# A change to a kernel

A Trainium2 kernel in Tile for eight cores. Each change is traced through the code before it is run; then its result is given, and at the end why.

## The inputs

From the reference program:

~~~python
kernel_name = 'mk_audio_tower_d1_tok_audfeat768_r4_43c7cb'
~~~

The reference program's inputs, by name, type and shape, before any split over the cores:

~~~text
x: bfloat16 [64, 256, 192]
L0_tok_gamma: bfloat16 [192]
L0_tok_beta: bfloat16 [192]
L0_tok_w: bfloat16 [192]
L0_tok_b: bfloat16 [1]
L0_attn_w_key: bfloat16 [512, 192]
L0_attn_w_value: bfloat16 [512, 192]
L0_attn_w_query: bfloat16 [512, 192]
L0_attn_w_gate: bfloat16 [8, 192]
L0_attn_w_out: bfloat16 [192, 512]
L0_ffn_gate_w: bfloat16 [192, 16]
L0_ffn_gate_b: bfloat16 [16]
L0_ffn_bias: bfloat16 [16]
L0_ffn_Wu: bfloat16 [16, 192, 128]
L0_ffn_bu: bfloat16 [16, 128]
L0_ffn_Wg: bfloat16 [16, 192, 128]
L0_ffn_bg: bfloat16 [16, 128]
L0_ffn_Wd: bfloat16 [16, 128, 192]
L0_ffn_bd: bfloat16 [16, 192]
L0_ffn_sWu: bfloat16 [192, 128]
L0_ffn_sbu: bfloat16 [128]
L0_ffn_sWg: bfloat16 [192, 128]
L0_ffn_sbg: bfloat16 [128]
L0_ffn_sWd: bfloat16 [128, 192]
L0_ffn_sbd: bfloat16 [192]
~~~

## The kernel

This version passes the check below.

~~~python
import contextlib
import ml_dtypes
import numpy as np
import concourse.bass as bass
import concourse.tile as tile
from concourse import mybir
F32 = mybir.dt.float32
I32 = mybir.dt.int32
BF = mybir.dt.bfloat16
ALU = mybir.AluOpType
ACTF = mybir.ActivationFunctionType
AX = mybir.AxisListType
PE = mybir.EngineType.PE
SP = mybir.EngineType.SP
DVE = mybir.EngineType.DVE
ACT = mybir.EngineType.Activation
POOL = mybir.EngineType.Pool
NB, D, S = 8, 192, 179
NH, E, HID = 8, 16, 128
DECAY = 0.95
EPS = 1e-5
TINY = -1e-30
NC_ = 6
QC = 4 * S
LAST = S - 160
TN = [128] * 5 + [4 * LAST]
NG = 6
HALF = 7
def input_shard_spec():
    return {}
def _consts():
    p = np.arange(128)
    s = p % 32
    t32 = np.tile(np.arange(32), 4)
    t19 = np.tile(np.arange(LAST), 4)
    hi = np.zeros((128, D))
    hi[np.arange(64), 128 + np.arange(64)] = 1
    hi[64 + np.arange(64), np.arange(64)] = 1
    mask = np.zeros((128, 204))
    mask[:, :128] = np.where(t32[None, :] > s[:, None], DECAY ** t32[None, :], 0.0)
    mask[:, 128:] = np.where(t19[None, :] > s[:, None], DECAY ** t19[None, :], 0.0)
    j = np.arange(256)
    thr = [np.where(j[None, :] < (128 * t + p)[:, None], TINY, 0.0) for t in range(2)]
    hb = [("eye", np.eye(128)), ("thr0", thr[0]), ("thr1", thr[1]),
          ("iota", np.broadcast_to(np.arange(D)[None, :], (128, D)))]
    h2 = [("ihi", hi), ("d32", np.broadcast_to(DECAY ** t32[None, :], (128, 128))),
          ("d19", np.broadcast_to(DECAY ** t19[None, :], (128, 4 * LAST)))]
    f = [("mask", mask), ("cg", np.stack([DECAY ** (-0.5 * (32.0 * c + s + 1.0)) for c in range(NC_)], 1))]
    out = []
    for group, dt in ((hb, ml_dtypes.bfloat16), (h2, ml_dtypes.bfloat16), (f, np.float32)):
        off, cols = {}, 0
        for name, a in group:
            off[name] = (cols, cols + a.shape[1])
            cols += a.shape[1]
        out.append((np.concatenate([a for _, a in group], 1).astype(dt), off))
    code = np.ascontiguousarray(np.broadcast_to((15 - np.arange(E, dtype=np.int32))[None, :], (128, E)))
    return out, code
def kernel(tc: tile.TileContext, ins: dict, outs: list) -> None:
    nc = tc.nc
    V = nc.vector
    A = nc.scalar
    G = nc.gpsimd
    T = nc.tensor
    out = outs[0][:, :, :]
    ins = {k: v[tuple(slice(None) for _ in v.shape)] for k, v in ins.items()}
    x = ins["x"]
    ((c1, o1), (c2, o2), (c3, o3)), code = _consts()
    c1_d = nc.inline_tensor(c1, name="c1_d")
    c2_d = nc.inline_tensor(c2, name="c2_d")
    c3_d = nc.inline_tensor(c3, name="c3_d")
    code_d = nc.inline_tensor(code, name="code_d")
    wt_d = nc.dram_tensor("wt_d", [NG, E, 256], BF)
    with contextlib.ExitStack() as es:
        P1 = es.enter_context(tc.sbuf_pool(name="p1", bufs=1))
        W2 = es.enter_context(tc.sbuf_pool(name="w2", bufs=2))
        W3 = es.enter_context(tc.sbuf_pool(name="w3", bufs=3))
        W6 = es.enter_context(tc.sbuf_pool(name="w6", bufs=11))
        W5 = es.enter_context(tc.sbuf_pool(name="w5", bufs=5))
        W7 = es.enter_context(tc.sbuf_pool(name="w7", bufs=8))
        W4 = es.enter_context(tc.sbuf_pool(name="w4", bufs=4))
        PS = es.enter_context(tc.psum_pool(name="ps", bufs=1))
        def ps(tag, bufs, shape=(128, 512), dt=F32):
            return PS.tile(list(shape), dt, tag=tag, bufs=bufs, name=tag)
        def misc(shape=(128, 512), dt=F32):
            return ps("misc", 3, shape, dt)
        def ubank(shape=(128, 512), dt=F32):
            return ps("u", 2, shape, dt)
        def gbank(shape=(128, 512), dt=F32):
            return ps("g", 2, shape, dt)
        def ybank(shape=(128, 2, D), dt=F32):
            return ps("y", 1, shape, dt)
        x0 = P1.tile([128, 1, 2, 2 * D], BF, name="x0")
        xs = P1.tile([128, NB, 2, 2 * D], BF, name="xs")
        k1 = P1.tile([128, c1.shape[1]], BF, name="k1")
        k2 = P1.tile([128, c2.shape[1]], BF, name="k2")
        k3 = P1.tile([128, c3.shape[1]], F32, name="k3")
        cod = P1.tile([128, E], I32, name="cod")
        C1 = lambda n: k1[:, o1[n][0]:o1[n][1]]
        C2 = lambda n: k2[:, o2[n][0]:o2[n][1]]
        C3 = lambda n: k3[:, o3[n][0]:o3[n][1]]
        eye = C1("eye")
        gb_ = P1.tile([128, 3, D], BF, name="gb_")
        tb = P1.tile([128, 1], BF, name="tb")
        wk = P1.tile([128, 4, 256], BF, name="wk")
        wv = P1.tile([128, 4, 256], BF, name="wv")
        wq = P1.tile([128, 4, D], BF, name="wq")
        wo = P1.tile([128, 2, 512], BF, name="wo")
        wgr = P1.tile([8, 256], BF, name="wgr")
        NE = E + 1
        wul = P1.tile([128, NE, HID], BF, name="wul")
        wgl = P1.tile([128, NE, HID], BF, name="wgl")
        whi = P1.tile([128, NE, HID], BF, name="whi")
        wd = P1.tile([128, NE, D], BF, name="wd")
        brow = P1.tile([64, HID], BF, name="brow")
        bdt = P1.tile([128, D], BF, name="bdt")
        gwl = P1.tile([128, 2, E], BF, name="gwl")
        gbb = P1.tile([128, 2, E], BF, name="gbb")
        gbr = P1.tile([128, E], BF, name="gbr")
        ones = P1.tile([128, 128], BF, name="ones")
        wz = P1.tile([128, 256], BF, name="wz")
        mhalf = P1.tile([128, 2], F32, name="mhalf")
        dmy = P1.tile([128, 1], F32, name="dmy")
        lnT0 = P1.tile([128, 2, D], BF, name="lnT0")
        KV = P1.tile([128, NC_, 2, 2, 256], BF, name="KV")
        order = es.enter_context(contextlib.ExitStack())
        order.enter_context(tc.manual_schedule(engines={PE, DVE, ACT, POOL, SP}))
        V.memset(dmy[:], 0.0)
        V.memset(wgr[:], 0.0)
        V.memset(bdt[:], 0.0)
        V.memset(gwl[:], 0.0)
        V.memset(brow[:], 0.0)
        G.memset(ones[:], 1.0)
        G.memset(gbr[:], 0.0)
        V.memset(lnT0[:, :, S:D], 0.0)
        G.memset(wz[:], 0.0)
        G.memset(mhalf[:], -0.5)
        G.memset(wk[:, :, D:256], 0.0)
        G.memset(wv[:, :, D:256], 0.0)
        G.memset(KV[:, :, :, 0, D:256], 0.0)
        def bcast(nm, n=D):
            return ins[nm].unsqueeze(0).to_broadcast([128, n])
        q = nc.sync
        a_ = nc.scalar
        a_.dma_start(out=x0[:, 0, :, D:2 * D], in_=x[0].rearrange("(t p) d -> p t d", t=2))
        a_.dma_start(out=gb_[:, 0], in_=bcast("L0_tok_gamma"))
        a_.dma_start(out=gb_[:, 1], in_=bcast("L0_tok_w"))
        a_.dma_start(out=gb_[:, 2], in_=bcast("L0_tok_beta"))
        a_.dma_start(out=tb[:], in_=bcast("L0_tok_b", 1))
        A.activation(out=dmy[:], in_=dmy[:], func=ACTF.Silu)
        q.dma_start(out=k1[:], in_=c1_d[:, :])
        pid = nc.sync.partition_id()
        def load_x(b):
            q.dma_start(out=xs[:, b:b + 2, :, D:2 * D].rearrange("p b t d -> p (b t) d"),
                        in_=x[bass.ds(pid * NB + b, 2)].rearrange("b (t p) d -> p (b t) d", t=2))
        q.dma_start(out=wgr[:, 0:D], in_=ins["L0_attn_w_gate"][:, :])
        load_x(0)
        q.dma_start(out=wk[:, :, 0:D], in_=ins["L0_attn_w_key"].rearrange("(a p) d -> p a d", p=128))
        q.dma_start(out=wv[:, :, 0:D], in_=ins["L0_attn_w_value"].rearrange("(a p) d -> p a d", p=128))
        load_x(2)
        q.dma_start(out=wq[:], in_=ins["L0_attn_w_query"].rearrange("(a p) d -> p a d", p=128))
        q.dma_start(out=wo[:, 0], in_=ins["L0_attn_w_out"][0:128])
        q.dma_start(out=wo[0:64, 1], in_=ins["L0_attn_w_out"][128:192])
        q.dma_start(out=k3[:], in_=c3_d[:, :])
        q.dma_start(out=k2[:], in_=c2_d[:, :])
        load_x(4)
        load_x(6)
        q.dma_start(out=gwl[:, 0], in_=ins["L0_ffn_gate_w"][0:128])
        q.dma_start(out=gwl[0:64, 1], in_=ins["L0_ffn_gate_w"][128:192])
        q.dma_start(out=gbr[0:1], in_=ins["L0_ffn_gate_b"].unsqueeze(0))
        q.dma_start(out=gbb[:, 1], in_=bcast("L0_ffn_bias", E))
        q.dma_start(out=cod[:], in_=code_d[:, :])
        q.dma_start(out=brow[0:16], in_=ins["L0_ffn_bu"][:, :])
        q.dma_start(out=brow[16:17], in_=ins["L0_ffn_sbu"].unsqueeze(0))
        q.dma_start(out=brow[32:48], in_=ins["L0_ffn_bg"][:, :])
        q.dma_start(out=brow[48:49], in_=ins["L0_ffn_sbg"].unsqueeze(0))
        q.dma_start(out=bdt[0:16], in_=ins["L0_ffn_bd"][:, :])
        q.dma_start(out=bdt[16:17], in_=ins["L0_ffn_sbd"].unsqueeze(0))
        q.dma_start(out=wul[:, E], in_=ins["L0_ffn_sWu"][0:128])
        q.dma_start(out=wgl[:, E], in_=ins["L0_ffn_sWg"][0:128])
        q.dma_start(out=whi[0:64, E], in_=ins["L0_ffn_sWu"][128:192])
        q.dma_start(out=whi[64:128, E], in_=ins["L0_ffn_sWg"][128:192])
        q.dma_start(out=wd[:, E], in_=ins["L0_ffn_sWd"][:, :])
        for e0, e1 in ((0, 3), (3, E)):
            q.dma_start(out=wul[:, e0:e1], in_=ins["L0_ffn_Wu"][e0:e1, 0:128].rearrange("e d h -> d e h"))
            q.dma_start(out=wgl[:, e0:e1], in_=ins["L0_ffn_Wg"][e0:e1, 0:128].rearrange("e d h -> d e h"))
            q.dma_start(out=whi[0:64, e0:e1], in_=ins["L0_ffn_Wu"][e0:e1, 128:192].rearrange("e d h -> d e h"))
            q.dma_start(out=whi[64:128, e0:e1], in_=ins["L0_ffn_Wg"][e0:e1, 128:192].rearrange("e d h -> d e h"))
            q.dma_start(out=wd[:, e0:e1], in_=ins["L0_ffn_Wd"][e0:e1].rearrange("e h d -> h e d"))
        gw = P1.tile([128, D], F32, name="gw")
        cst = P1.tile([128, 1], F32, name="cst")
        junk0 = P1.tile([128, D], F32, name="junk0")
        eyef = P1.tile([128, 128], F32, name="eyef")
        def lnpart(xt, b, t):
            return xt[:, b, t, 0:D]
        def xpart(xt, b, t):
            return xt[:, b, t, D:2 * D]
        def blk3(xt, b, t, k):
            return xt[:, b, t, 128 * k:128 * k + 128]
        class Stats:
            def __init__(self, xt, b0, nb, nm):
                n2 = nb * 2
                self.xt, self.b0, self.nm = xt, b0, nm
                self.st = P1.tile([128, n2, 6], F32, name=nm + "st")
                self.mv = P1.tile([128, n2, 2], F32, name=nm + "mv")
                self.dc = P1.tile([128, n2], F32, name=nm + "dc")
                self.rs = P1.tile([128, n2], F32, name=nm + "rs")
                self.nmr = P1.tile([128, n2], F32, name=nm + "nmr")
                self.s1 = P1.tile([128, n2], F32, name=nm + "s1")
                self.sc = P1.tile([128, n2], F32, name=nm + "sc")
                self.rk = P1.tile([128, n2], F32, name=nm + "rk")
                self.oh = P1.tile([128, nb, 2, D], BF, name=nm + "oh")
                self.sb = {}
            def bn(self, b):
                for t in range(2):
                    V.bn_stats(out=self.st[:, 2 * b + t], in_=xpart(self.xt, self.b0 + b, t))
            def ag(self, b):
                c2 = slice(2 * b, 2 * b + 2)
                for t in range(2):
                    V.bn_aggr(out=self.mv[:, 2 * b + t], in_=self.st[:, 2 * b + t])
                V.tensor_scalar(out=self.rs[:, c2], in0=self.mv[:, c2, 1], scalar1=EPS, scalar2=None, op0=ALU.add)
                G.tensor_tensor(out=self.rs[:, c2], in0=self.rs[:, c2], in1=mhalf[:], op=ALU.pow)
            def dots(self, b, eng):
                for t in range(2):
                    i = 2 * b + t
                    j = W2.tile([128, D], BF, name="junk")
                    eng.scalar_tensor_tensor(out=j[:], in0=xpart(self.xt, self.b0 + b, t), scalar=self.mv[:, i, 0:1],
                                             in1=gw[:], op0=ALU.subtract, op1=ALU.mult, accum_out=self.dc[:, i:i + 1])
            def score(self, b):
                c2 = slice(2 * b, 2 * b + 2)
                V.tensor_tensor(out=self.s1[:, c2], in0=self.dc[:, c2], in1=self.rs[:, c2], op=ALU.mult)
                V.scalar_tensor_tensor(out=self.nmr[:, c2], in0=self.mv[:, c2, 0], scalar=-1.0, in1=self.rs[:, c2],
                                       op0=ALU.mult, op1=ALU.mult)
                V.tensor_scalar(out=self.sc[:, c2], in0=self.s1[:, c2], scalar1=cst[:], scalar2=None, op0=ALU.add)
            def pe(self, b):
                sb = self.sb[b] = misc((128, 256))
                for t in range(2):
                    i = b * 2 + t
                    T.matmul(sb[:, t * 128:(t + 1) * 128], lhsT=self.sc[:, i:i + 1].to_broadcast([128, 128]),
                             rhs=eyef[:], start=(t == 0), stop=True, skip_group_check=True)
            def ln(self, b, eng=None):
                for t in range(2):
                    i = b * 2 + t
                    o_, i_ = lnpart(self.xt, self.b0 + b, t), xpart(self.xt, self.b0 + b, t)
                    if eng is None:
                        A.activation(out=o_, in_=i_, func=ACTF.Identity, scale=self.rs[:, i:i + 1],
                                     bias=self.nmr[:, i:i + 1])
                    else:
                        eng.tensor_scalar(out=o_, in0=i_, scalar1=self.rs[:, i:i + 1], scalar2=self.nmr[:, i:i + 1],
                                          op0=ALU.mult, op1=ALU.add)
            def rank(self, b):
                for t in range(2):
                    i = b * 2 + t
                    j = W2.tile([128, 256], BF, name="junk2")
                    V.scalar_tensor_tensor(out=j[:], in0=self.sb[b][:], scalar=self.sc[:, i:i + 1], in1=C1("thr%d" % t),
                                           op0=ALU.subtract, op1=ALU.is_gt, accum_out=self.rk[:, i:i + 1])
            def hot(self, b, eng):
                for t in range(2):
                    i = b * 2 + t
                    eng.tensor_scalar(out=self.oh[:, b, t], in0=C1("iota"), scalar1=self.rk[:, i:i + 1], scalar2=None,
                                      op0=ALU.is_equal)
        mps = ybank()
        pa2 = misc()
        def warm(n):
            for _ in range(n):
                T.matmul(pa2[:, 0:256], lhsT=wz[:, 0:128], rhs=wz[:], start=True, stop=True)
        warm(27)
        z = Stats(x0, 0, 1, "z")
        o = Stats(xs, 0, 4, "o")
        w_ = Stats(xs, 4, 4, "w")
        z.bn(0)
        z.ag(0)
        V.tensor_copy(eyef[:], eye)
        wgT = misc((128, 16), BF)
        wgs = P1.tile([128, 16], BF, name="wgs")
        T.transpose(wgT[:, 0:8], wgr[:, 0:128], eye[0:8, 0:8])
        T.transpose(wgT[:, 8:16], wgr[:, 128:256], eye[0:8, 0:8])
        A.copy(wgs[:], wgT[:])
        wge = P1.tile([128, 16, 64], BF, name="wge")
        G.tensor_copy(wge[:], wgs[:].unsqueeze(2).to_broadcast([128, 16, 64]))
        V.tensor_tensor(out=gw[:], in0=gb_[:, 0], in1=gb_[:, 1], op=ALU.mult)
        z.dots(0, V)
        V.scalar_tensor_tensor(out=junk0[:], in0=gb_[:, 2], scalar=1.0, in1=gb_[:, 1], op0=ALU.mult, op1=ALU.mult,
                               accum_out=cst[:])
        V.tensor_tensor(out=cst[:], in0=cst[:], in1=tb[:], op=ALU.add)
        z.score(0)
        z.pe(0)
        z.ln(0, G)
        o.bn(0)
        z.rank(0)
        z.hot(0, V)
        o.ag(0)
        wT = {}
        def turn(nm, w):
            t_ = ubank((128, 2, 512), BF)
            for a in range(4):
                T.transpose(t_[:, 0, a * 128:(a + 1) * 128], w[:, a, 0:128], eye)
                T.transpose(t_[:, 1, a * 128:(a + 1) * 128], w[:, a, 128:256], eye)
            wT[nm] = P1.tile([128, 2, 512], BF, name="wT" + nm)
            A.copy(wT[nm][:], t_[:])
        turn("k", wk)
        turn("v", wv)
        warm(3)
        tp = misc((128, 2, D))
        for blk in range(2):
            for t in range(2):
                T.matmul(tp[:, blk], lhsT=blk3(x0, 0, t, blk), rhs=z.oh[:, 0, t], start=(blk == 0 and t == 0),
                         stop=(t == 1), skip_group_check=True)
        V.tensor_copy(lnT0[:, :, 0:S], tp[:, :, 0:S])
        woT = P1.tile([128, 4, D], BF, name="woT")
        def turn_out(a2):
            t_ = misc((128, 2, 256), BF)
            for a in range(2):
                aa = a2 * 2 + a
                T.transpose(t_[:, a, 0:128], wo[:, 0, aa * 128:(aa + 1) * 128], eye)
                T.transpose(t_[:, a, 128:192], wo[0:64, 1, aa * 128:(aa + 1) * 128], eye[0:64, 0:64])
            A.activation(out=woT[:, 2 * a2:2 * a2 + 2], in_=t_[:, :, 0:D], func=ACTF.Copy, scale=0.05)
        kT0 = P1.tile([128, 4, D], BF, name="kT0")
        vT0 = P1.tile([128, 4, D], BF, name="vT0")
        def kv0(a):
            kv = ubank((128, 2, D))
            zz = gbank((128, D))
            for blk in range(2):
                T.matmul(zz[:], lhsT=wge[:, 8 * blk + 2 * a:8 * blk + 2 * a + 2].rearrange("p a c -> p (a c)"),
                         rhs=lnT0[:, blk], start=(blk == 0), stop=(blk == 1))
            for i, nm in enumerate("kv"):
                for blk in range(2):
                    T.matmul(kv[:, i], lhsT=wT[nm][:, blk, a * 128:(a + 1) * 128], rhs=lnT0[:, blk],
                             start=(i == 0 and blk == 0), stop=(blk == 1), skip_group_check=True)
            th = W2.tile([128, D], F32, name="th0")
            A.activation(out=th[:], in_=zz[:], func=ACTF.Tanh, scale=0.5)
            A.copy(kT0[:, a], kv[:, 0])
            return lambda: V.scalar_tensor_tensor(out=vT0[:, a], in0=th[:], scalar=1.0, in1=kv[:, 1], op0=ALU.add,
                                                  op1=ALU.mult)
        o.dots(0, V)
        warm(6)
        v0 = kv0(0)
        v1 = kv0(1)
        warm(4)
        o.bn(1)
        o.score(0)
        o.pe(0)
        o.ln(0)
        o.ag(1)
        v0()
        v2 = kv0(2)
        o.dots(1, V)
        o.rank(0)
        o.hot(0, G)
        v1()
        warm(6)
        v3 = kv0(3)
        o.score(1)
        o.pe(1)
        turn_out(0)
        warm(4)
        turn_out(1)
        warm(5)
        o.ln(1)
        o.bn(2)
        o.ag(2)
        v2()
        o.dots(2, V)
        v3()
        o.rank(1)
        o.hot(1, G)
        o.score(2)
        o.pe(2)
        o.bn(3)
        o.ag(3)
        o.ln(2, G)
        o.dots(3, V)
        bias = P1.tile([128, 64], F32, name="bias")
        bmin = P1.tile([128, 1], F32, name="bmin")
        bpos = P1.tile([128, E], F32, name="bpos")
        KT = P1.tile([128, NC_, 2, 2, 128], BF, name="KT")
        Mb = P1.tile([128, NC_, 2, D], BF, name="Mb")
        def chunk(c):
            kvs = []
            for hb in range(2):
                kv = (ubank if hb else gbank)((128, 2 * D))
                kvs.append(kv)
                for h4 in range(4):
                    h = hb * 4 + h4
                    r0 = 64 * (h % 2)
                    for i, (l, r) in enumerate([(kT0, wq), (vT0, woT)]):
                        T.matmul(kv[32 * h4:32 * h4 + 32, i * D:(i + 1) * D],
                                 lhsT=l[r0:r0 + 64, h // 2, 32 * c:32 * c + 32], rhs=r[r0:r0 + 64, h // 2],
                                 start=(i == 0), stop=(i == 1), tile_position=(r0, 32 * h4), skip_group_check=True)
            yield
            for hb in range(2):
                A.activation(out=KV[:, c, hb, :, 0:D], in_=kvs[hb][:].rearrange("p (i d) -> p i d", i=2),
                             func=ACTF.Copy, scale=C3("cg")[:, c:c + 1])
            yield
            kt = misc((128, 2, 2, 128), BF)
            for hb in range(2):
                for blk in range(2):
                    T.transpose(kt[:, hb, blk], KV[:, c, hb, 0, 128 * blk:128 * blk + 128], eye)
            if c < NC_ - 1:
                for blk in range(2):
                    for hb in range(2):
                        T.matmul(mps[:, blk], lhsT=KV[:, c, hb, 0, 128 * blk:128 * blk + 128], rhs=KV[:, c, hb, 1, 0:D],
                                 start=(c == 0 and hb == 0 and blk == 0), stop=(hb == 1), skip_group_check=True)
            yield
            A.activation(out=KT[:, c], in_=kt[:], func=ACTF.Copy, scale=float(DECAY ** (32 * c)))
            if c < NC_ - 1:
                A.activation(out=Mb[:, c + 1], in_=mps[:], func=ACTF.Copy, scale=float(DECAY ** (32 * (c + 1))))
            yield
        xTs, xDs = {}, {}
        for g_ in range(NG):
            xTs[g_] = P1.tile([128, 3, 256 if g_ % 3 < 2 else QC - 512], BF, name="xT%d" % g_)
            xDs[g_] = P1.tile([128, 2, 256 if g_ % 3 < 2 else QC - 512], BF, name="xD%d" % g_)
        def gather_mm(qd, pa, k, b4):
            oh = (o, w_)[qd].oh
            for t in range(2):
                T.matmul(pa[:].rearrange("p (c b s) -> p c b s", c=4, b=4)[:, :, b4],
                         lhsT=blk3(xs, qd * 4 + b4, t, k), rhs=oh[:, b4, t, 0:128].rearrange("p (c s) -> p c s", c=4),
                         start=(b4 == 0 and t == 0), stop=(t == 1), skip_group_check=True)
        def decayed(g_, lo):
            n = 256 - lo
            G.tensor_tensor(out=xDs[g_][:, :, lo:256].rearrange("p k (c s) -> p k c s", s=128),
                            in0=xTs[g_][:, 0:2, lo:256].rearrange("p k (c s) -> p k c s", s=128),
                            in1=C2("d32").unsqueeze(1).unsqueeze(1).to_broadcast([128, 2, n // 128, 128]), op=ALU.mult)
        def gather_last(qd, k):
            pb = misc((128, QC - 512))
            oh = (o, w_)[qd].oh
            for b4 in range(4):
                for (a0, n0, n1) in ((b4 * 32, 128, 160), (128 + b4 * LAST, 160, S)):
                    for t in range(2):
                        T.matmul(pb[:, a0:a0 + n1 - n0], lhsT=blk3(xs, qd * 4 + b4, t, k), rhs=oh[:, b4, t, n0:n1],
                                 start=(b4 == 0 and t == 0 and n0 == 128), stop=(t == 1), skip_group_check=True)
            yield
            A.copy(xTs[3 * qd + 2][:, k], pb[:])
            if k < 2:
                G.tensor_tensor(out=xDs[3 * qd + 2][:, k, 0:128], in0=xTs[3 * qd + 2][:, k, 0:128], in1=C2("d32"),
                                op=ALU.mult)
                G.tensor_tensor(out=xDs[3 * qd + 2][:, k, 128:], in0=xTs[3 * qd + 2][:, k, 128:], in1=C2("d19"),
                                op=ALU.mult)
            yield
        def gather1():
            for k in range(3):
                pa = misc()
                for b4 in range(4):
                    gather_mm(1, pa, k, b4)
                yield
                for h in range(2):
                    A.copy(xTs[3 + h][:, k], pa[:, 256 * h:256 * h + 256])
                if k == 2:
                    decayed(3, 128)
                yield
            yield
            decayed(4, 0)
            yield
        grp = {}
        late2 = []
        late = []
        left = []
        mq = []
        def mic(n):
            for _ in range(min(n, len(mq))):
                mq.pop(0)()
        def flush():
            while late:
                late.pop(0)()
        wbfs = [P1.tile([128, 2, 128], BF, name="wbf%d" % i) for i in range(3)]
        for t_ in wbfs:
            G.memset(t_[:], 0.0)
            G.memset(t_[:, :, 16:17], 1.0)
        def front(gi):
            qd, g3 = divmod(gi, 3)
            xT, xD = xTs[gi], xDs[gi]
            ns = [TN[2 * g3], TN[2 * g3 + 1]]
            last = ns[1] != 128
            h1 = W5.tile([128, 2, D], F32, name="h1")
            xtT = W4.tile([128, 2, 256], BF, name="xtT")
            wbf = wbfs[gi % 3]
            mv2 = W2.tile([128, 2, 2], F32, name="mv2")
            st2 = W2.tile([128, 2, 6], F32, name="st2")
            rst = W2.tile([128, 2], F32, name="rst")
            xt = W2.tile([128, 2, 256], BF, name="xt")
            sp = misc((128, 2, 2, 128))
            for j in range(2):
                c = 2 * g3 + j
                for hb in range(2):
                    for blk in range(2):
                        T.matmul(sp[:, j, hb, 0:ns[j]], lhsT=KT[:, c, hb, blk], rhs=xT[:, blk, j * 128:j * 128 + ns[j]],
                                 start=(j == 0 and hb == 0 and blk == 0), stop=(blk == 1), skip_group_check=True)
            yield
            sT = W2.tile([128, 2, 2, 128], BF, name="sT")
            mk = C3("mask")
            if not last:
                V.tensor_tensor(out=sT[:].rearrange("p j h n -> p (j h) n"), in0=sp[:].rearrange("p j h n -> p (j h) n"),
                                in1=mk[:, 0:128].unsqueeze(1).to_broadcast([128, 4, 128]), op=ALU.mult)
            else:
                V.tensor_tensor(out=sT[:, 0], in0=sp[:, 0], in1=mk[:, 0:128].unsqueeze(1).to_broadcast([128, 2, 128]),
                                op=ALU.mult)
                V.tensor_tensor(out=sT[:, 1, :, 0:ns[1]], in0=sp[:, 1, :, 0:ns[1]],
                                in1=mk[:, 128:128 + ns[1]].unsqueeze(1).to_broadcast([128, 2, ns[1]]), op=ALU.mult)
            yield
            hp = misc((128, 2, D))
            for j in range(2):
                c, n = 2 * g3 + j, ns[j]
                cs = slice(j * 128, j * 128 + n)
                o_ = hp[0:n, j]
                mm = [(o_, xT[:, 1, cs], C2("ihi")), (hp[0:n, j, 0:128], xT[:, 0, cs], eye),
                      (hp[0:n, j, 64:192], xT[:, 2, cs], eye)]
                if c > 0:
                    mm += [(o_, xD[:, blk, cs], Mb[:, c, blk]) for blk in range(2)]
                mm += [(o_, sT[:, j, hb, 0:n], KV[:, c, hb, 1, 0:D]) for hb in range(2)]
                for i, (ot, l, r) in enumerate(mm):
                    T.matmul(ot, lhsT=l, rhs=r, start=(i == 0 and j == 0), stop=(i == len(mm) - 1), skip_group_check=True)
            yield
            if last:
                V.memset(mv2[:], 1.0)
                V.memset(h1[:, 1], 0.0)
            if last:
                A.copy(h1[:, 0], hp[:, 0])
                A.copy(h1[0:ns[1], 1], hp[0:ns[1], 1])
            else:
                A.copy(h1[:], hp[:])
            for j in range(2):
                V.bn_stats(out=st2[0:ns[j], j], in_=h1[0:ns[j], j])
            for j in range(2):
                V.bn_aggr(out=mv2[0:ns[j], j], in_=st2[0:ns[j], j])
            V.tensor_scalar(out=rst[:], in0=mv2[:, :, 1], scalar1=EPS, scalar2=None, op0=ALU.add)
            late2.append(lambda: G.tensor_tensor(out=rst[:], in0=rst[:], in1=mhalf[:], op=ALU.pow))
            if gi == 0:
                late2.pop()()
            yield
            yield
            nm2 = W2.tile([128, 2], F32, name="nm2")
            V.scalar_tensor_tensor(out=nm2[:], in0=mv2[:, :, 0], scalar=-1.0, in1=rst[:], op0=ALU.mult, op1=ALU.mult)
            yield
            yield
            for j in range(2):
                A.activation(out=xt[:, j, 0:D], in_=h1[:, j], func=ACTF.Identity, scale=rst[:, j:j + 1],
                             bias=nm2[:, j:j + 1])
            A.copy(xt[:, :, D:256], xt[:, :, 128:D])
            yield
            tp2 = misc((128, 2, 256), BF)
            for j in range(2):
                for blk in range(2):
                    T.transpose(tp2[:, blk, j * 128:(j + 1) * 128], xt[:, j, 128 * blk:128 * blk + 128], eye)
            yield
            A.copy(xtT[:], tp2[:])
            grp[gi] = dict(h1=h1, xtT=xtT, ns=ns, last=last)
            yield
            lgp = misc((128, 2, E))
            for j in range(2):
                for blk in range(2):
                    T.matmul(lgp[:, j], lhsT=xtT[:, blk, j * 128:(j + 1) * 128], rhs=gwl[:, blk],
                             start=(j == 0 and blk == 0), stop=False, skip_group_check=True)
                T.matmul(lgp[:, j], lhsT=ones[:], rhs=gbr[:], start=False, stop=True, skip_group_check=True)
            yield
            r3 = W2.tile([128, 2], F32, name="r3")
            V.tensor_reduce(out=r3[:], in_=lgp[:], axis=AX.X, op=ALU.max, negate=True)
            th = W2.tile([128, 2, E], F32, name="th")
            def tanh():
                for j in range(2):
                    A.activation(out=th[:, j], in_=lgp[:, j], func=ACTF.Tanh, bias=r3[:, j:j + 1])
            late.append(tanh)
            yield
            yield
            lg = W2.tile([128, 2, E], F32, name="lg")
            ex = W2.tile([128, 2, E], F32, name="ex")
            sm = W2.tile([128, 2], F32, name="sm")
            pr = W2.tile([128, 2, E], F32, name="pr")
            s_ = W2.tile([128, 2, E], F32, name="s_")
            gs = W2.tile([128, 2, 8], F32, name="gs")
            m8 = W2.tile([128, 2, 8], F32, name="m8")
            n8 = W2.tile([128, 2, 8], F32, name="n8")
            s2 = s_[:].rearrange("p t (g k) -> p t g k", k=2)
            crow = lambda n: cod[:, 16 - n:16].unsqueeze(1).to_broadcast([128, 2, n])
            def tagged(t_, n):
                V.scalar_tensor_tensor(out=t_[:].bitcast(I32), in0=t_[:].bitcast(I32), scalar=-16, in1=crow(n),
                                       op0=ALU.bitwise_and, op1=ALU.bitwise_or)
            def top(o_, i_):
                for j in range(2):
                    V.max(out=o_[:, j], in_=i_[:, j])
            done = gi
            mq.extend([
                lambda: V.tensor_scalar(out=lg[:], in0=th[:], scalar1=-1.0, scalar2=1.0, op0=ALU.mult, op1=ALU.add),
                lambda: V.reciprocal(lg[:], lg[:]),
                lambda: V.scalar_tensor_tensor(out=ex[:], in0=th[:], scalar=1.0, in1=lg[:], op0=ALU.add, op1=ALU.mult),
                lambda: V.tensor_reduce(out=sm[:], in_=ex[:], axis=AX.X, op=ALU.add),
                lambda: V.reciprocal(sm[:], sm[:]),
                lambda: V.scalar_tensor_tensor(out=pr[:], in0=ex[:], scalar=2.5,
                                               in1=sm[:].unsqueeze(2).to_broadcast([128, 2, E]),
                                               op0=ALU.mult, op1=ALU.mult),
                lambda: V.tensor_tensor(out=s_[:], in0=pr[:], in1=bpos[:].unsqueeze(1).to_broadcast([128, 2, E]),
                                        op=ALU.add),
                lambda: (V.tensor_tensor(out=gs[:], in0=s2[:, :, :, 0], in1=s2[:, :, :, 1], op=ALU.add),
                         tagged(s_, 16)),
                lambda: tagged(gs, 8),
                lambda: top(m8, gs),
                lambda: V.tensor_tensor(out=gs[:], in0=gs[:], in1=m8[:, :, 3:4].to_broadcast([128, 2, 8]), op=ALU.is_ge),
                lambda: V.tensor_tensor(out=s2, in0=s2, in1=gs[:].unsqueeze(3).to_broadcast([128, 2, 8, 2]),
                                        op=ALU.mult),
                lambda: top(n8, s_),
                lambda: V.tensor_tensor(out=s_[:], in0=s_[:], in1=n8[:, :, 3:4].to_broadcast([128, 2, E]), op=ALU.is_ge),
                lambda: V.tensor_tensor(out=wbf[:, :, 0:E], in0=s_[:], in1=pr[:], op=ALU.mult),
                lambda: left.append(done)])
            if gi == 0:
                mic(8)
            yield
            while done not in left:
                mic(1)
            wTt = W3.tile([128, 256], BF, name="wTt")
            wtp = misc((128, 2, 128), BF)
            for j in range(2):
                T.transpose(wtp[:, j], wbf[:, j], eye)
            yield
            A.copy(wTt[:], wtp[:].rearrange("p a b -> p (a b)"))
            wba = W2.tile([128, HALF, 256], BF, name="wba")
            wbb = W2.tile([128, E - HALF, 256], BF, name="wbb")
            nc.sync.dma_start(out=wt_d[gi], in_=wTt[0:E, :])
            grp[gi].update(wT=wTt, wb=lambda e, k: wba[:, e:e + k] if e < HALF else wbb[:, e - HALF:e - HALF + k])
            nc.sync.dma_start(out=wba[:], in_=wt_d[gi, 0:HALF].unsqueeze(0).to_broadcast([128, HALF, 256]))
            nc.sync.dma_start(out=wbb[:], in_=wt_d[gi, HALF:E].unsqueeze(0).to_broadcast([128, E - HALF, 256]))
            yield
        evs = [P1.tile([128, 8, 2 * D], BF, name="ev%d" % i) for i in range(NG - 1)]
        evl = [P1.tile([(128, 80)[i], 8, D], BF, name="evl%d" % i) for i in range(2)]
        cc = es.enter_context(tc.collective(replica_groups=[list(range(8))],
                                            shared_outs=[e_[:] for e_ in evs + evl], sems=NG + 1))
        PAIRS = [(E, 0)] + [(e, e + 1) for e in range(1, 15, 2)] + [(15,)]
        def up(gi, pair):
            d = grp[gi]
            xtT = d["xtT"]
            gn = sum(d["ns"])
            U = ubank((128, 2, 256))
            Gt = gbank((128, 2, 256))
            hi_first = gi * 9 + PAIRS.index(pair) & 1
            def lo():
                for i, e in enumerate(pair):
                    for ps_, w in ((U, wul), (Gt, wgl)):
                        T.matmul(ps_[:, i, 0:gn], lhsT=w[:, e], rhs=xtT[:, 0, 0:gn], start=not hi_first and i == 0,
                                 stop=bool(hi_first), skip_group_check=True)
            def hi():
                for i, e in enumerate(pair):
                    for ps_, r in ((U, 0), (Gt, 64)):
                        T.matmul(ps_[:, i, 0:gn], lhsT=whi[r:r + 64, e], rhs=xtT[r:r + 64, 1, 0:gn],
                                 start=bool(hi_first) and i == 0, stop=not hi_first, skip_group_check=True)
            for part in ((hi, lo) if hi_first else (lo, hi)):
                part()
            yield
            su = W3.tile([128, 2, 256], BF, name="su")
            act = W6.tile([128, 2, 256], BF, name="act")
            for i, e in enumerate(pair):
                A.activation(out=su[:, i, 0:gn], in_=U[:, i, 0:gn], func=ACTF.Silu, bias=bias[:, e:e + 1])
            for i, e in enumerate(pair):
                V.scalar_tensor_tensor(out=act[:, i, 0:gn], in0=Gt[:, i, 0:gn], scalar=bias[:, 32 + e:33 + e],
                                       in1=su[:, i, 0:gn], op0=ALU.add, op1=ALU.mult)
                mic(1)
            yield act
        def weigh(gi, pair, act, on_v):
            d = grp[gi]
            gn = sum(d["ns"])
            aw = W7.tile([128, 2, 256], BF, name="aw")
            i0 = 1 if pair[0] == E else 0
            e, k = pair[i0], len(pair) - i0
            wb = d["wb"](e, k)
            eng = V if on_v or gi == NG - 1 and 12 < pair[0] < E else G
            eng.tensor_tensor(out=aw[:, i0:i0 + k, 0:gn], in0=act[:, i0:i0 + k, 0:gn], in1=wb[:, :, 0:gn], op=ALU.mult)
            return [(e_, act[:, 0] if e_ == E else aw[:, i]) for i, e_ in enumerate(pair)]
        def down(gi, first, res, final):
            d = grp[gi]
            ns = d["ns"]
            if first:
                d["y"] = ybank()
                for j in range(2):
                    T.matmul(d["y"][0:ns[j], j], lhsT=d["wT"][:, j * 128:j * 128 + ns[j]], rhs=bdt[:], start=(j == 0),
                             stop=False, skip_group_check=True)
            y = d["y"]
            for e, a in res:
                for j in range(2):
                    T.matmul(y[0:ns[j], j], lhsT=a[:, j * 128:j * 128 + ns[j]], rhs=wd[:, e], start=False,
                             stop=final, skip_group_check=True)
        def finish(gi):
            d = grp[gi]
            y, ns = d["y"], d["ns"]
            d["yo"] = yo = [W2.tile([128, D], BF, name="yo%d" % j) for j in range(2)] if gi == NG - 1 else \
                W2.tile([128, 2, D], BF, name="yo")
            if d["last"]:
                V.memset(yo[1][:] if gi == NG - 1 else yo[:, 1], 0.0)
                for j in range(2):
                    V.tensor_tensor(out=yo[j][0:ns[j]] if gi == NG - 1 else yo[0:ns[j], j], in0=y[0:ns[j], j],
                                    in1=d["h1"][0:ns[j], j], op=ALU.add)
            else:
                V.tensor_tensor(out=yo[:], in0=y[:], in1=d["h1"][:], op=ALU.add)
        def send(gi):
            yo = grp[gi]["yo"]
            parts = [(evs[gi][:], yo[:].rearrange("p a d -> p (a d)"), gi)] if gi < NG - 1 else \
                [(evl[j][:], yo[j][0:(128, 80)[j]], gi + j) for j in range(2)]
            for ev, src, sm in parts:
                inc = cc.remote_dma_broadcast_einops(ev, src, remote_sem=cc.sems[sm], repeat="R p f -> S p R f")
                cc.wait_inc(cc.sems[sm], inc or 16, acquire=[ev])
        def store(gi):
            if gi < NG - 1:
                for _ in range((4, 3, 3, 2, 0)[gi]):
                    yield
            ns = grp[gi]["ns"]
            qd, g3 = divmod(gi, 3)
            for j in range(2):
                c = 2 * g3 + j
                n4 = ns[j] // 4
                for b4 in range(4):
                    q_ = nc.scalar if gi == NG - 1 and b4 % 2 else nc.sync
                    ev = evs[gi][b4 * n4:(b4 + 1) * n4, :, j * D:(j + 1) * D] if gi < NG - 1 else \
                        evl[j][b4 * n4:(b4 + 1) * n4]
                    q_.dma_start(out=out.rearrange("(r w) s d -> s w r d", r=8)[32 * c:32 * c + n4, qd * 4 + b4], in_=ev)
                    if b4 == 3:
                        yield
        def step(*gens):
            for g_ in gens:
                next(g_, None)
        ck = [chunk(c) for c in range(NC_)]
        F = [front(i) for i in range(NG)]
        warm(4)
        step(ck[0], ck[1], ck[0], ck[1])
        warm(6)
        o.score(3)
        o.rank(2)
        o.pe(3)
        o.ln(3, G)
        step(ck[0], ck[0])
        o.hot(2, V)
        o.rank(3)
        o.hot(3, V)
        pas = [ubank(), gbank(), pa2]
        def gathers(*bs):
            for b4 in bs:
                for k in range(3):
                    gather_mm(0, pas[k], k, b4)
        gathers(0, 1, 2)
        step(ck[1], ck[1])
        w_.bn(0)
        gathers(3)
        V.tensor_copy(xTs[0][:, 0], pas[0][:, 0:256])
        A.copy(xTs[0][:, 1], pas[1][:, 0:256])
        V.tensor_copy(xTs[0][:, 2], pas[2][:, 0:256])
        decayed(0, 128)
        step(F[0])
        warm(7)
        w_.ag(0)
        w_.bn(1)
        A.copy(xTs[1][:, 1], pas[1][:, 256:512])
        step(F[0])
        step(F[0])
        V.tensor_copy(xTs[1][:, 0], pas[0][:, 256:512])
        V.tensor_copy(xTs[1][:, 2], pas[2][:, 256:512])
        step(F[0])
        decayed(1, 0)
        w_.ag(1)
        step(ck[2])
        bT = misc((128, 64), BF)
        T.transpose(bT[:], brow[:], eye[0:64, 0:64])
        warm(14)
        step(F[0], F[0], F[0], F[0])
        w_.dots(0, V)
        V.tensor_copy(bias[:], bT[:])
        V.tensor_scalar(out=gwl[:], in0=gwl[:], scalar1=0.5, scalar2=None, op0=ALU.mult)
        V.tensor_scalar(out=gbr[:], in0=gbr[:], scalar1=0.5, scalar2=None, op0=ALU.mult)
        step(F[0], F[0])
        step(ck[2])
        V.tensor_reduce(out=bmin[:], in_=gbb[:, 1], axis=AX.X, op=ALU.min)
        V.tensor_scalar(out=bpos[:], in0=gbb[:, 1], scalar1=bmin[:], scalar2=2.5, op0=ALU.subtract, op1=ALU.mult)
        w_.bn(2)
        w_.ag(2)
        w_.dots(1, V)
        warm(6)
        step(F[0], F[0])
        flush()
        at = {}
        def plan(slot, gen, bank=True):
            at.setdefault(slot, []).append((gen, bank))
        def fn(a=None, b=None):
            if a:
                a()
            yield
            if b:
                b()
            yield
        def plan_front(i, slots):
            for sl, bank in zip(slots, (1, 1, 0, 0, 1, 1, 0, 1)):
                if sl is not None:
                    plan(sl, F[i], bank)
        plan_front(0, (None,) * 6 + (0, 3))
        plan(0, ck[2])
        plan(0, ck[3], False)
        plan(1, ck[3])
        plan(2, ck[4], False)
        plan(3, ck[4])
        plan(4, ck[5], False)
        plan(5, ck[5])
        plan(2, fn(b=lambda: (w_.dots(2, V), w_.bn(3), w_.ag(3))), False)
        plan(4, fn(b=lambda: w_.dots(3, V)), False)
        for b in range(4):
            plan((0, 2, 4, 5)[b], fn(b=lambda b=b: w_.score(b)), False)
            plan((2, 4, 6, 7)[b], fn(a=lambda b=b: w_.pe(b),
                                     b=lambda b=b: (w_.rank(b), w_.hot(b, V if b == 3 else G), w_.ln(b, G))))
        for k in range(3):
            plan((2, 4, 6)[k], gather_last(0, k))
        plan_front(1, (2, 4, 5, 5, 7, 9, 10, 16))
        plan_front(2, (8, 10, 12, 13, 15, 17, 18, 24))
        g1 = gather1()
        for sl, bank in zip((9, 9, 11, 12), (1, 1, 1, 0)):
            plan(sl, g1, bank)
        for k in range(3):
            plan(13 + 2 * k, gather_last(1, k))
        for i, s0 in ((3, 12), (4, 19), (5, 25)):
            plan_front(i, [s0 + k for k in (0, 2, 4, 5, 7, 9, 10, 16)])
        ready = (6, 20, 28, 32, 39, 45)
        pend_w, pend_d, stores, ends = [], [], [], []
        for sl in range(9 * NG + 6):
            gi, p = divmod(sl, 9)
            todo = at.get(sl, [])
            n, first = -1, []
            while todo and (n + todo[0][1] <= 2):
                n += todo[0][1]
                first.append(todo.pop(0)[0])
            if sl & 1 and gi < NG:
                u_ = up(gi, PAIRS[p])
                next(u_)
            step(*first)
            def rest():
                for g_, _ in todo:
                    step(g_)
                    step(g_)
            def downs():
                while (sl & 1 or gi >= NG) and pend_d and sl - pend_d[0][0] >= (2 if gi < NG else 0):
                    _, g_, p_, res = pend_d.pop(0)
                    down(g_, p_ == 0, res, p_ == 8)
                    if p_ == 8:
                        ends.append(g_)
                        if gi < NG:
                            break
            if sl & 1 == 0:
                step(*first)
                rest()
                downs()
                if gi < NG:
                    u_ = up(gi, PAIRS[p])
                    next(u_)
            if gi < NG:
                pend_w.append((sl, gi, p, next(u_)))
            if sl & 1:
                step(*first)
            flush()
            for k in range(2):
                if pend_w and len(pend_d) < 8 and sl >= ready[pend_w[0][1]]:
                    _, g_, p_, a = pend_w.pop(0)
                    pend_d.append((sl, g_, p_, weigh(g_, PAIRS[p_], a, k == 1 and g_ > 2)))
            late.extend(late2)
            late2.clear()
            flush()
            if sl & 1:
                rest()
                flush()
                mic(3)
                downs()
            for g_ in ends:
                finish(g_)
                send(g_)
                stores.append(store(g_))
            ends = []
            step(*stores)
        for g_ in ends:
            finish(g_)
            send(g_)
            stores.append(store(g_))
        for f in stores:
            for _ in f:
                pass
~~~

## The check

Each version is built for the chip and then run in the instruction-level simulator with its race detector on. The run must end, and the outputs must be finite and agree with the reference within bounds. A version can fail by a data race, a semaphore race, a deadlock, NaN or inf, wrong values, a read of memory that it has not written, or a refusal by the build. The simulator fills memory that was never written with NaN and refuses most reads of bytes that still belong to an earlier tile. Tile gives a tile its slot at its first write; tiles of one tag take their slots in the order in which the code first writes them, while other ready work may be reordered; a deadlock over slots is found when the kernel is built.

## Change 1, to the kernel above

~~~diff
--- before.py
+++ after.py
@@ -658,7 +658,7 @@
             i0 = 1 if pair[0] == E else 0
             e, k = pair[i0], len(pair) - i0
             wb = d["wb"](e, k)
-            eng = V if on_v or gi == NG - 1 and 12 < pair[0] < E else G
+            eng = V if on_v or gi == NG - 1 and 10 < pair[0] < E else G
             eng.tensor_tensor(out=aw[:, i0:i0 + k, 0:gn], in0=act[:, i0:i0 + k, 0:gn], in1=wb[:, :, 0:gn], op=ALU.mult)
             return [(e_, act[:, 0] if e_ == E else aw[:, i]) for i, e_ in enumerate(pair)]
         def down(gi, first, res, final):
@@ -791,24 +791,24 @@
         plan(3, ck[4])
         plan(4, ck[5], False)
         plan(5, ck[5])
-        plan(2, fn(b=lambda: (w_.dots(2, V), w_.bn(3), w_.ag(3))), False)
-        plan(4, fn(b=lambda: w_.dots(3, V)), False)
+        plan(3, fn(b=lambda: (w_.dots(2, V), w_.bn(3), w_.ag(3))), False)
+        plan(5, fn(b=lambda: w_.dots(3, V)), False)
         for b in range(4):
-            plan((0, 2, 4, 5)[b], fn(b=lambda b=b: w_.score(b)), False)
-            plan((2, 4, 6, 7)[b], fn(a=lambda b=b: w_.pe(b),
+            plan((0, 2, 5, 7)[b], fn(b=lambda b=b: w_.score(b)), False)
+            plan((2, 4, 7, 9)[b], fn(a=lambda b=b: w_.pe(b),
                                      b=lambda b=b: (w_.rank(b), w_.hot(b, V if b == 3 else G), w_.ln(b, G))))
         for k in range(3):
             plan((2, 4, 6)[k], gather_last(0, k))
-        plan_front(1, (2, 4, 5, 5, 7, 9, 10, 16))
+        plan_front(1, (2, 4, 5, 5, 7, 9, 10, 17))
         plan_front(2, (8, 10, 12, 13, 15, 17, 18, 24))
         g1 = gather1()
-        for sl, bank in zip((9, 9, 11, 12), (1, 1, 1, 0)):
+        for sl, bank in zip((11, 11, 12, 13), (1, 1, 1, 0)):
             plan(sl, g1, bank)
         for k in range(3):
-            plan(13 + 2 * k, gather_last(1, k))
-        for i, s0 in ((3, 12), (4, 19), (5, 25)):
+            plan(14 + 2 * k, gather_last(1, k))
+        for i, s0 in ((3, 13), (4, 19), (5, 25)):
             plan_front(i, [s0 + k for k in (0, 2, 4, 5, 7, 9, 10, 16)])
-        ready = (6, 20, 28, 32, 39, 45)
+        ready = (6, 21, 28, 33, 39, 45)
         pend_w, pend_d, stores, ends = [], [], [], []
         for sl in range(9 * NG + 6):
             gi, p = divmod(sl, 9)
@@ -826,7 +826,7 @@
                     step(g_)
                     step(g_)
             def downs():
-                while (sl & 1 or gi >= NG) and pend_d and sl - pend_d[0][0] >= (2 if gi < NG else 0):
+                while (sl & 1 or sl >= 9 * NG - 4) and pend_d and sl - pend_d[0][0] >= (2 if gi < NG else 0):
                     _, g_, p_, res = pend_d.pop(0)
                     down(g_, p_ == 0, res, p_ == 8)
                     if p_ == 8:
~~~

### Trace

**Step 1. Hunks in order.**
- `weigh`: the threshold `12 < pair[0] < E` becomes `10 < pair[0] < E`. In group 5, pair (11,12) moves its `aw` product from Pool to Vector.
- Plan table: `w_.dots(2)`, `bn(3)`, `ag(3)` move to slot 3 and `dots(3)` to slot 5. `score` moves to (0,2,5,7); `pe`/`rank`/`hot`/`ln` to (2,4,7,9). These touch `w_` stats, `misc` banks and `oh`.
- Front 1's last entry moves from 16 to 17. `gather1` moves to 11,11,12,13, `gather_last(1,k)` to 14,16,18, and front 3 starts at 13.
- `ready` becomes (6, 21, 28, 33, 39, 45). Groups 1 and 3 are weighed a slot later, which touches the lifetimes of `act` (11 slots) and `aw` (8).
- `downs`: even slots from 50 on may also emit down matmuls into the `y` bank.

**Step 2. Vector weigh.** `aw`, `act` and `wb` are SBUF tiles, and `V.tensor_tensor` on them is the operation already used for (13,14). Pair (11,12) has i0 = 0, k = 2 and e = 11 ≥ HALF, so it uses `wbb[:, 4:6]`, within 9. The operands are legal and in bounds.

**Step 3. Stats order.** Is any score issued before its dots? `dots(2)` is the second step of slot 3 and `score(2)` that of slot 5. `dots(3)` is in slot 5 and `score(3)` in slot 7. `pe(2)` is the first step in slot 7 and `pe(3)` in slot 9. `ag(2)` runs before the loop and `ag(3)` in slot 3. `ln(3)` and `hot(3)` come in slot 9. Every producer precedes its consumer.

**Step 4. Gather and front 3.** `gather1` needs eight steps: three matmul/copy pairs, one empty step, then `decayed(4, 0)`. Four plan entries give two steps each. Blocks k = 0,1 finish in slot 11, k = 2 with `decayed(3, 128)` in slot 12, `decayed(4, 0)` in slot 13. Front 3 reads `xTs[3]` in slot 13 and `xDs[3]` in slot 15. Front 4 starts at 19. `gather_last(1,2)` ends in slot 18, before front 5 at 25. No read comes before its write.

**Step 5. Front 1's last entry.** Entry 8 emits `wTt`, the write of `wt_d[1]` and the `wba`/`wbb` loads. It now falls in slot 17, ahead of `step(*stores)` there. The `mq` entries of front 1 were added in slot 10, so `while done not in left: mic(1)` ends. `ready[1]` = 21 lies after 17, so `grp[1]["wb"]` exists. For group 3 the loads come at slot 13+16 = 29, before 33.

**Step 6. Tail downs.** Slots 50 and 52 are even and now pass the condition. The age test still asks for 2 slots, and popping is FIFO, so the accumulation order into `y` is unchanged. Nothing is read before `weigh` produced it.

**Step 7. `act` slots with `ready[1]` = 21.** Each slot below 54 writes one `act`, numbered here by slot. Group 0 is weighed 0,1 in slot 6; 2,3 in 7; 4,5 in 8; 6,7 in 9; 8 in 10. Its downs fall in slots 9 (0–3), 11 (4–7) and 13 (8). The next pending item is act 9 of group 1, held until slot 21. Acts 9 to 19 are eleven tiles and fill `bufs=11`. Act 20 is a twelfth. Does it find a slot?

In slot 21 the loop `for k in range(2)` weighs 9 and 10. Both are on Pool, since `k == 1 and g_ > 2` is false for group 1. Act 9 belongs to pair (E,0), and `act[:, 0] if e_ == E` makes the PE read it in `down`, so its slot stays held until then. Act 10 is free after Pool's weigh. Act 20 can therefore take act 10's slot, provided Pool reaches that weigh. Pool's own operands for it, `wba` and group 0's released `aw`, do not depend on act 20. So act 20 is only late.

**Step 8. Act 21.** Held tiles are 9, 11–19 and 20: eleven. A slot comes either from weigh(11) on Pool or from down(9) on PE.
- Down(9): its entry carries slot 21, and `sl - pend_d[0][0] >= 2` on an odd slot gives slot 23. There, PE has up(23) ahead of it. Up(23) writes a `g` bank (`gbank`, 2 bufs) that must be freed by the read of `Gt` in act 21. So down(9) stands behind act 21.
- Weigh(11): it is emitted in slot 22, since slot 21 spent its two on 9 and 10.

What sits on Pool between weigh(10) and weigh(11)? Front 4 has s0 = 19, so its entry 2 is in slot 21. In an odd slot the order is: `step(*first)` (the hp matmuls), `pend_w.append((sl, gi, p, next(u_)))`, which emits act 21 on Vector, then `step(*first)` again. That second step emits `V.bn_stats`, `V.bn_aggr` and `V.tensor_scalar(out=rst[:]...)`, all behind act 21 on Vector. It also appends `late2.append(lambda: G.tensor_tensor(out=rst[:], ...pow))`. After the weigh loop, `late.extend(late2)` and `flush()` put that pow on Pool in slot 21.

So Pool's order is weigh(9), weigh(10), pow(rst of front 4), weigh(11). The pow needs Vector's `rst`, which is behind act 21, which needs the slot that weigh(11) releases. The ring is closed: Vector act 21 → Pool weigh(11) → Pool pow → Vector rst → Vector act 21.

**Step 9. Could order or slots break the ring?** `tc.manual_schedule(engines={PE, DVE, ACT, POOL, SP})` names Pool, Vector and PE, so the code's order is taken as each queue's order; the Trainium skill's PSUM page also calls the Vector and GpSimd queues strict FIFO. Could an earlier act be free? Acts 0–8 had all been consumed by slot 13, and their slots are already counted among the eleven.

The same count on the passing code: with `ready[1]` = 20, weigh(9) and (10) are in slot 20 and weigh(11) and (12) in slot 21, both before the pow in `late2`. Act 21 takes act 11's slot before Pool meets the pow. The old constant just fits, and the count agrees with it.

**Step 10. Group 3 at 33.** Group 1's weighs now end in slot 25 and group 2's start at 28. Act 27 is group 3's first; by slot 33 at most acts 27–33 and a few of group 2 are held, well under eleven. This place adds no further fault.

**Step 11. Weighing.** The moved stats, gathers, front 1 entry, tail downs and Vector product all keep producers ahead of consumers. The delayed weigh of group 1 leaves act 21 without a slot until weigh(11), and front 4's pow stands in front of that weigh on Pool while waiting for Vector work behind act 21. This depends on queue order rather than timing, so it should occur on every schedule, most likely found as a slot deadlock at build. The remaining doubt is whether the builder holds Pool to code order at the pow. The forecast is a deadlock.

Verdict before the run: it deadlocks (chance of passing: 8 in 100).

### Result

The version deadlocked.

~~~text
concourse.bass_interp.DeadlockException: Deadlock detected!
Tile act_1820 (needed by I-1823, InstTensorScalarPtr from kernel.py::650) is waiting for a slot of tag 'act' (without tag= or offset=, a tile's tag is its name) of pool 'w6' (bufs=11); all of that tag's slots are held by act_1291, act_1407, act_1469, act_1503, act_1558, act_1593, act_1637, act_1660, act_1720, act_1757, act_1786.
Tile g_1877 (needed by I-1879, InstMatmult from kernel.py::640) is waiting for a slot of tag 'g' (without tag= or offset=, a tile's tag is its name) of pool 'ps' (bufs=2); all of that tag's slots are held by g_1795, g_1854.
If the tiles on a line above must be live at the same time, raise bufs= for their tag or give some of them another tag.
Core 0, ins I-1824, InstMax from kernel.py::578 deadlocked waiting for instruction I-1823, InstTensorScalarPtr from kernel.py::650 to start in instruction I-1824
Core 0, ins I-1825, InstMax from kernel.py::578 deadlocked waiting for instruction I-1824, InstMax from kernel.py::578 to start in instruction I-1825
Core 0, ins I-1826, InstTensorScalarPtr from kernel.py::650 deadlocked waiting for instruction I-1823, InstTensorScalarPtr from kernel.py::650 to start in instruction I-1826
Core 0, ins I-1826, InstTensorScalarPtr from kernel.py::650 deadlocked waiting for instruction I-1825, InstMax from kernel.py::578 to start in instruction I-1826
Core 0, ins I-1827, InstTensorTensor from kernel.py::595 deadlocked waiting for instruction I-1824, InstMax from kernel.py::578 to complete in instruction I-1827
Core 0, ins I-1827, InstTensorTensor from kernel.py::595 deadlocked waiting for instruction I-1825, InstMax from kernel.py::578 to complete in instruction I-1827
Core 0, ins I-1827, InstTensorTensor from kernel.py::595 deadlocked waiting for instruction I-1826, InstTensorScalarPtr from kernel.py::650 to start in instruction I-1827
[cut]
~~~

## Trying a fix

Step 8 found this ring: `act_1820` is act 21 of slot 21, and its eleven holders are acts 9 and 11 to 20; `g_1877` is up(23). The fault is `ready[1]` = 21. A repair can put weigh(11) before front 4's pow without more SBUF.

~~~diff
--- before.py
+++ after.py
@@ -809,5 +809,5 @@
         for i, s0 in ((3, 13), (4, 19), (5, 25)):
             plan_front(i, [s0 + k for k in (0, 2, 4, 5, 7, 9, 10, 16)])
-        ready = (6, 21, 28, 33, 39, 45)
+        ready = (6, 20, 28, 33, 39, 45)
         pend_w, pend_d, stores, ends = [], [], [], []
         for sl in range(9 * NG + 6):
~~~

Weigh(9) and weigh(10) fall in slot 20, weigh(11) and weigh(12) in slot 21 before `late.extend(late2)`, so act 21 gets act 11's slot. Front 1's loads in slot 17 still precede. Group 3 at 33 leaves about seven acts, and `pend_d` never exceeds eight; the tail finishes group 4 before group 5 opens `y`. The remaining risk is a hidden fault in the moved stats or gathers, which looks small. Chance of passing: 89 in 100.

The patched version passed the check.

The pass confirms that `ready[1]` back at 20 cures the deadlock; the patched version was not run on a chip. It gives up the one-slot delay of group 1's weighing and keeps the other hunks, none tested alone. With more SBUF, a twelfth slot, `bufs=12` on `w6`, would likely also serve act 21; that was not run. The ring's Pool side was read from the code.

## Why change 1 failed

The deciding rule is code order on each queue, set by `tc.manual_schedule`: an instruction that frees a slot cannot pass one that waits ahead of it on its own queue. The first kernel ran short of slots too, since both acts 20 and 21 are written before the weigh that frees their slot. It was protected because nothing on Pool ahead of either weigh waited for Vector work behind those acts.

On a chip. The build stops while the instructions are being ordered, so no program exists and nothing reaches a chip.

The trace in hindsight. Steps 7 and 8 decided it: the count of acts against `bufs=11`, and the ring through the `pow`. Recounted, gather1's eight steps, group 1's weighs ending in slot 25 and the seven acts from 27 to 33 all hold. The doubt in step 11, "whether the builder holds Pool to code order at the pow", is settled in effect: the version deadlocked, and the patched version, which moves group 1's weighs one slot earlier, passes.

To carry over. When a consumer in a manually ordered schedule starts a slot later, recount the live tiles of its tag. For each tile without a slot, check that the instruction which frees one does not stand, on its own queue, behind work that waits for that tile's writer.
